# A change to a kernel

A Trainium2 kernel in Tile for eight cores. Each change is traced through the code before it is run; then its result is given, and at the end why.

## The inputs

From the reference program:

~~~python
kernel_name = 'mk_recurrent_d1_jaxref_r4_8e75fa'
~~~

The reference program's inputs, by name, type and shape, before any split over the cores:

~~~text
L0_attn_x: bfloat16 [8, 1024, 256]
L0_attn_Wq: bfloat16 [256, 256]
L0_attn_Wk: bfloat16 [256, 256]
L0_attn_Wv: bfloat16 [256, 256]
L0_attn_Wo: bfloat16 [256, 256]
L0_attn_rel_emb: bfloat16 [32, 16]
L0_ffn_router_weight: bfloat16 [8, 256]
L0_ffn_gate_up_proj: bfloat16 [8, 512, 256]
L0_ffn_down_proj: bfloat16 [8, 256, 256]
~~~

## The kernel

This version passes the check below.

~~~python
from contextlib import ExitStack
import numpy as np
import ml_dtypes
from math import log
import concourse.bass as bass
from concourse import mybir
from concourse.libnrt import PhysicalAddress, logical_to_physical_core_id
from concourse.replica_groups import get_dma_mask_from_physical
F32 = mybir.dt.float32
BF = mybir.dt.bfloat16
I32 = mybir.dt.int32
U32 = mybir.dt.uint32
ACT = mybir.ActivationFunctionType
ALU = mybir.AluOpType
AX = mybir.AxisListType
BFN = ml_dtypes.bfloat16
S, D, H, HD, E, F = 1024, 256, 16, 16, 8, 256
NT = S // 128
NSL = 23
RW = 258
MESH = ("core_a", "core_b", "hbm")
GROUP = [list(range(8))]
SAFE_DOT = (40.0 / 64.0) ** 2
def input_shard_spec():
    return {
        "L0_attn_x": (MESH, None, None),
        "L0_ffn_gate_up_proj": (MESH, None, None),
        "L0_ffn_down_proj": (MESH, None, None),
    }
def _rope_table():
    inv = 1.0 / 10000.0 ** (np.arange(0, HD, 2, dtype=np.float32) / HD)
    fr = np.outer(np.arange(S, dtype=np.float32), inv)
    emb = np.concatenate([fr, fr], -1)
    blk = np.concatenate([np.cos(emb).T, np.sin(emb).T], 0)
    return np.tile(blk, (4, 1)).astype(np.float32)
def _buckets():
    rp = np.arange(256)
    large = 16 + (np.log(np.maximum(rp.astype(np.float32), 1.0) / np.float32(16)) / np.float32(log(8)) * np.float32(16)).astype(np.int32)
    return np.where(rp < 16, rp, np.minimum(large, 31))
def _bias_onehot():
    b = _buckets()
    o = np.zeros((33, 384), np.float32)
    for j in range(383):
        d = j - 127
        if d < 0:
            o[32, j] = 1.0
        else:
            o[b[d], j] += 1.0
            o[31, j] -= 1.0
    return o
def _dupsum():
    r = np.arange(128)
    return ((r[:, None] // 32 == r[None] // 32) & (r[:, None] % 16 == r[None] % 16)).astype(np.float32)
def _bf_consts():
    i = np.eye(128, dtype=np.float32)
    u = np.triu(np.ones((128, 128), np.float32), 1)
    r = np.arange(128) // 16
    return np.concatenate([i, (r[:, None] == r[None]), _dupsum(), u, np.ones((128, 128), np.float32)], 1).astype(BFN)
def _row_ids():
    t = np.arange(NT)[None, :, None] * 128 + np.arange(128)[:, None, None]
    return (t + 1024 * np.arange(2)[None, None, :]).astype(np.int32)
def _small_consts():
    e = np.arange(8, dtype=np.float32)
    t = np.arange(24, dtype=np.float32)
    return np.tile(np.concatenate([e, t])[None], (128, 1)).astype(np.float32)
def kernel(tc, ins, outs):
    nc = tc.nc
    x = ins["L0_attn_x"]
    out = outs[0]
    c_bf = nc.inline_tensor(_bf_consts(), name="c_bf")
    c_rope = nc.inline_tensor(_rope_table(), name="c_rope")
    c_oh = nc.inline_tensor(_bias_onehot().astype(BFN), name="c_bias_onehot")
    c_rid = nc.inline_tensor(_row_ids().reshape(128, 16), name="c_rid")
    c_sm = nc.inline_tensor(_small_consts(), name="c_small")
    eb_dram = nc.dram_tensor("eb_scratch", [16, 384], BF)
    xg_d = nc.dram_tensor("xg_scratch", [NSL * 128, RW], BF)
    y_d = nc.dram_tensor("y_scratch", [2 * S, D], BF)
    tab_d = nc.dram_tensor("bias_scratch", [16, 384], F32)
    PE, AC, DV, PO, SP = (mybir.EngineType.PE, mybir.EngineType.Activation, mybir.EngineType.DVE, mybir.EngineType.Pool, mybir.EngineType.SP)
    with (
        tc.sbuf_pool(name="const", bufs=1) as cp,
        tc.sbuf_pool(name="keep", bufs=1) as kp,
        ExitStack() as work,
    ):
        tp = work.enter_context(tc.sbuf_pool(name="tmp", bufs=2))
        pS = work.enter_context(tc.psum_pool(name="psS", bufs=2))
        pA = work.enter_context(tc.psum_pool(name="psA", bufs=1))
        pM = work.enter_context(tc.psum_pool(name="psM", bufs=3))
        def misc(dt=F32):
            t = pM.tile([128, 512], F32, tag="m")
            return t if dt == F32 else t[:].bitcast(BF)
        xb = kp.tile([128, NT, D], BF, name="xb")
        xr = x[0].rearrange("(t p) d -> p t d", p=128)
        cbf = cp.tile([128, 640], BF, name="cbf")
        ident, own, dup, utri, ones = (cbf[:, i * 128:(i + 1) * 128] for i in range(5))
        wraw = {}
        for nm in ("Wq", "Wk", "Wv", "Wo"):
            wraw[nm] = cp.tile([128, 2, D], BF, name="w_" + nm)
        def loadw(eng, nm):
            eng.dma_start(out=wraw[nm][:], in_=ins["L0_attn_" + nm][:, :].rearrange("(b p) n -> p b n", p=128))
        gu = cp.tile([128, 4, D], BF, name="gu")
        dn = cp.tile([128, 2, F], BF, name="dn")
        rw = cp.tile([E, D], BF, name="rw")
        rope = [cp.tile([128, 512], F32, name="rope%d" % n) for n in range(2)]
        oh = cp.tile([33, 384], BF, name="oh")
        rel = cp.tile([33, H], BF, name="rel")
        sm = cp.tile([128, 32], F32, name="sm")
        rid = cp.tile([128, 16], I32, name="rid")
        fill = cp.tile([128, RW], BF, name="fill")
        xn = kp.tile([128, NT, 2, RW], BF, name="xn", tag="xy")
        KZ = [[kp.tile([128, 4, 512], BF, name="KZ%d%d" % (g, n)) for n in range(2)] for g in range(4)]
        xnT = [kp.tile([128, 2, 512], BF, name="xnT%d" % n) for n in range(2)]
        xnR = [kp.tile([128, 2, 512], BF, name="xnR%d" % n) for n in range(2)]
        QT = [[kp.tile([128, 512], BF, name="QT%d%d" % (g, n)) for n in range(2)] for g in range(4)]
        VA = [kp.tile([128, H, 17], BF, name="VA%d" % t) for t in range(NT)]
        EB = [kp.tile([128, 4, 256], BF, name="EB%d" % g) for g in range(4)]
        wall = kp.tile([128, 8, 1536], BF, name="wall", tag="big")
        wmine = kp.tile([128, 1536], BF, name="wmine")
        G = [kp.tile([128, D], F32, name="G%d" % t) for t in range(NT)]
        ctx = [kp.tile([128, 2, D], BF, name="ctx%d" % i) for i in range(4)]
        ymine = kp.tile([128, NT, D], BF, name="ymine")
        yy_ = []
        mh = kp.tile([128, NT], F32, name="mh")
        nc.vector.memset(rel[:], -1.0e9)
        nc.gpsimd.memset(mh[:], -0.5)
        nc.gpsimd.memset(fill[:], 2.0)
        nc.sync.dma_start(out=xb[:, 0:4, :], in_=xr[:, 0:4, :])
        nc.scalar.dma_start(out=cbf[:], in_=c_bf[:, :])
        loadw(nc.sync, "Wk")
        loadw(nc.scalar, "Wq")
        nc.sync.dma_start(out=rel[0:32, :], in_=ins["L0_attn_rel_emb"][:, :])
        nc.scalar.dma_start(out=oh[:], in_=c_oh[:, :])
        nc.sync.dma_start(out=gu[:], in_=ins["L0_ffn_gate_up_proj"][0].rearrange("(b p) d -> p b d", p=128))
        nc.scalar.dma_start(out=xb[:, 4:8, :], in_=xr[:, 4:8, :])
        nc.sync.dma_start(out=rope[0][:], in_=c_rope[:, 0:512])
        nc.sync.dma_start(out=dn[:], in_=ins["L0_ffn_down_proj"][0].rearrange("(b p) d -> p b d", p=128))
        loadw(nc.scalar, "Wv")
        nc.sync.dma_start(out=rw[:], in_=ins["L0_ffn_router_weight"][:, :])
        nc.sync.dma_start(out=sm[:], in_=c_sm[:, :])
        nc.sync.dma_start(out=rid[:], in_=c_rid[:, :])
        nc.vector.memset(KZ[0][0][:], 0.0)
        nc.vector.memset(KZ[1][0][:], 0.0)
        nc.gpsimd.memset(KZ[2][0][:].bitcast(F32), 0.0)
        nc.gpsimd.memset(KZ[3][0][:].bitcast(F32), 0.0)
        pb = misc()
        nc.tensor.matmul(pb[0:16, 0:384], lhsT=rel[:], rhs=oh[:], start=True, stop=True)
        eb0 = tp.tile([16, 384], BF, name="eb0", bufs=1)
        nc.scalar.activation(eb0[:], pb[0:16, 0:384], ACT.Exp)
        nc.scalar.dma_start(out=eb_dram[:, :], in_=eb0[:])
        tab0 = tp.tile([16, 384], F32, name="tab0", tag="P", bufs=4)
        nc.scalar.copy(tab0[:], pb[0:16, 0:384])
        nc.scalar.dma_start(out=tab_d[:, :], in_=tab0[:])
        def padded(nm):
            wp = cp.tile([128, 2, H, 4, 8], BF, name="p_" + nm)
            wv = wraw[nm][:].rearrange("p b (h u e) -> p b h u e", h=H, u=2)
            for b in range(2):
                if nm == "Wk":
                    nc.scalar.copy(wp[:, b, :, 0:2, :], wv[:, b])
                    nc.scalar.mul(wp[:, b, :, 2, :], wv[:, b, :, 1, :], -1.0)
                    nc.scalar.copy(wp[:, b, :, 3, :], wv[:, b, :, 0, :])
                else:
                    nc.gpsimd.tensor_copy(wp[:, b, :, 0:2, :], wv[:, b])
                    nc.gpsimd.tensor_scalar(wp[:, b, :, 2, :], wv[:, b, :, 1, :], -1.0, 0.0, ALU.mult, ALU.add)
                    nc.gpsimd.tensor_copy(wp[:, b, :, 3, :], wv[:, b, :, 0, :])
            return wp[:].rearrange("p b h u e -> p b (h u e)")
        lnt = {}
        def ln_stats(hf):
            st = tp.tile([128, 4, 6], F32, name="st%d" % hf, bufs=1)
            mv = tp.tile([128, 4, 2], F32, name="mv%d" % hf, bufs=1)
            ve = tp.tile([128, 4], F32, name="ve%d" % hf, bufs=1)
            rstd = tp.tile([128, 4], F32, name="rstd%d" % hf, bufs=1)
            for i in range(4):
                nc.vector.bn_stats(st[:, i, :], xb[:, 4 * hf + i, :])
            for i in range(4):
                nc.vector.bn_aggr(mv[:, i, :], st[:, i, :])
            nc.vector.tensor_scalar(ve[:], mv[:, :, 1], 1e-5, None, ALU.add)
            lnt["pow"] = nc.gpsimd.tensor_tensor(rstd[:], ve[:], mh[:, 0:4], ALU.pow)
            lnt[hf] = (mv, rstd)
        def ln_norm(hf):
            mv, rstd = lnt[hf]
            for i in range(4):
                t = 4 * hf + i
                last = nc.vector.tensor_scalar(xn[:, t, 0, 0:256], xb[:, t, :], mv[:, i, 0:1], rstd[:, i:i + 1], ALU.subtract, ALU.mult)
            return last
        def ln_turn(hf):
            for db in range(2):
                px = misc(BF)
                for i in range(4):
                    nc.tensor.transpose(px[:, i * 128:(i + 1) * 128], xn[:, 4 * hf + i, 0, db * 128:(db + 1) * 128], ident)
                last = nc.vector.tensor_copy(xnT[hf][:, db, :], px[:, 0:512])
            for db in range(2):
                lnt["rev"] = nc.gpsimd.tensor_copy(xnR[hf][:, db, :].rearrange("p (t q) -> p t q", t=4), rev(xnT[hf][:, db, :]))
            return last
        def rev(ap):
            return bass.AP(ap.tensor, ap.offset + 127, [list(ap.ap[0]), [128, 4], [-1, 128]])
        turned = {}
        def qk(g, n):
            pk = misc()
            for b in range(2):
                nc.tensor.matmul(pk[:], lhsT=wkp[:, b, g * 128:(g + 1) * 128], rhs=rev(xnT[n][:, b, :]), start=b == 0, stop=b == 1)
            ka = tp.tile([128, 512], BF, name="ka", tag="kk", bufs=4)
            nc.vector.tensor_tensor(ka[:].rearrange("p (t q) -> p t q", t=4), pk[:].rearrange("p (t q) -> p t q", t=4), rev(rope[n][:]), ALU.mult)
            if n:
                yield
            pq = misc()
            for b in range(2):
                nc.tensor.matmul(pq[:], lhsT=wqp[:, b, g * 128:(g + 1) * 128], rhs=xnT[n][:, b, :], start=b == 0, stop=b == 1)
            turned[g, n] = nc.vector.scalar_tensor_tensor(QT[g][n][:], pq[:], 0.25, rope[n][:], ALU.mult, ALU.mult)
            yield
            pd = misc()
            nc.tensor.matmul(pd[:], lhsT=dup, rhs=ka[:], start=True, stop=True)
            if n == 0 and g < 2:
                for j in range(4):
                    (nc.scalar.copy if j < 2 else nc.vector.tensor_copy)(KZ[g][n][32 * j:32 * j + 32, j, :], pd[32 * j:32 * j + 32, :])
            else:
                kd = tp.tile([128, 512], BF, name="kd", tag="kk", bufs=4)
                nc.scalar.copy(kd[:], pd[:])
                if n:
                    yield
                for j in range(4):
                    nc.sync.dma_start(out=KZ[g][n][32 * j:32 * j + 32, j, :], in_=kd[32 * j:32 * j + 32, :])
            yield
        def vproj(t):
            pv = misc()
            for b in range(2):
                nc.tensor.matmul(pv[:, 0:256], lhsT=xnR[t // 4][:, b, (t % 4) * 128:(t % 4) * 128 + 128], rhs=wraw["Wv"][:, b, :], start=b == 0, stop=b == 1)
            nc.scalar.copy(VA[t][:, :, 0:16], pv[:, 0:256].rearrange("p (h e) -> p h e", h=H))
        S_, A_ = {}, {}
        units = [(qb, g, kt) for g in range(4) for qb in (0, 1) for kt in range(2 * qb + 2)]
        units += [(qb, g, kt) for qb in (2, 3) for g in range(4) for kt in range(2 * qb + 2)]
        def geo(u):
            qb, g, kt = u
            q0 = max(kt * 128, qb * 256)
            return q0, qb * 256 + 256 - q0, q0 - kt * 128
        def scores(i):
            qb, g, kt = units[i]
            q0, w, c0 = geo(units[i])
            s = pS.tile([128, 4, 256], F32, tag="s")
            qo = q0 % 512
            for j in range(4):
                nc.tensor.matmul(s[:, j, 0:w], lhsT=KZ[g][kt // 4][:, j, (kt % 4) * 128:(kt % 4) * 128 + 128], rhs=QT[g][qb // 2][:, qo:qo + w], start=True, stop=True)
            S_[i] = s
        def expo(i):
            qb, g, kt = units[i]
            q0, w, c0 = geo(units[i])
            P = tp.tile([128, 4, 256], BF, tag="P", bufs=4)
            s = S_[i]
            nc.scalar.activation(P[:, :, 0:w], s[:, :, 0:w], ACT.Exp)
            S_[i] = P
        def nearby(i):
            qb, g, kt = units[i]
            q0, w, c0 = geo(units[i])
            P = S_[i]
            if c0 < 256:
                nw = min(256 - c0, w)
                nc.vector.tensor_tensor(P[:, :, 0:nw], P[:, :, 0:nw], EB[g][:, :, c0:c0 + nw], ALU.mult)
        def values(i):
            qb, g, kt = units[i]
            q0, w, c0 = geo(units[i])
            P = S_.pop(i)
            if kt == 0:
                A_[qb, g] = pA.tile([128, 2, 4, 17], F32, tag="acc", name="acc")
            acc = A_[qb, g]
            first = kt == 0
            for qt in range(2):
                qa = qb * 256 + qt * 128
                if qa < q0:
                    continue
                for j in range(4):
                    pvm = nc.tensor.matmul(acc[:, qt, j, :], lhsT=P[:, j, qa - q0: qa - q0 + 128], rhs=VA[kt][:, 4 * g + j, :], start=first, stop=(kt == qb * 2 + qt), skip_group_check=True)
                    first = False
            return pvm
        def norm(i):
            qb, g, kt = units[i]
            if kt != 2 * qb + 1:
                return
            av = tp.tile([128, 2, 4, 17], F32, tag="av")
            nc.vector.tensor_copy(av[:], A_.pop((qb, g))[:])
            rec = tp.tile([128, 2, 4], F32, tag="rec")
            nc.vector.reciprocal(rec[:], av[:, :, :, 16])
            (nc.gpsimd if qb == 2 else nc.vector).tensor_tensor(ctx[qb][:, :, 64 * g:64 * g + 64].rearrange("p t (j e) -> p t j e", j=4), av[:, :, :, 0:16], rec[:].unsqueeze(3).to_broadcast([128, 2, 4, 16]), ALU.mult)
        def final(t):
            qb, qt = t // 2, t % 2
            pcb = misc(BF)
            for b in range(2):
                nc.tensor.transpose(pcb[:, b * 128:(b + 1) * 128], ctx[qb][:, qt, b * 128:(b + 1) * 128], ident)
            yield
            cT = tp.tile([128, 2, 128], BF, tag="cT")
            nc.vector.tensor_copy(cT[:], pcb[:, 0:256].rearrange("p (b q) -> p b q", b=2))
            yield
            ps = misc()
            for b in range(2):
                nc.tensor.matmul(ps[:, 0:256], lhsT=cT[:, b, :], rhs=wraw["Wo"][:, b, :], start=b == 0, stop=b == 1)
            yield
            sg = tp.tile([128, 256], F32, tag="sgf")
            nc.vector.scalar_tensor_tensor(sg[:], ps[:, 0:256], 0.5, G[t][:], ALU.mult, ALU.mult)
            (nc.vector if qb == 3 else nc.gpsimd).tensor_tensor(ymine[:, t, :], sg[:], xb[:, t, :], ALU.add)
            yield
        def wtrans(c):
            pt = misc(BF)
            if c < 2:
                for fb in range(4):
                    nc.tensor.transpose(pt[:, fb * 128:(fb + 1) * 128], gu[:, fb, c * 128:(c + 1) * 128], ident)
            else:
                for fb in range(2):
                    for hb in range(2):
                        nc.tensor.transpose(pt[:, fb * 256 + hb * 128: fb * 256 + hb * 128 + 128], dn[:, hb, fb * 128:(fb + 1) * 128], ident)
            nc.scalar.copy(wmine[:, c * 512:(c + 1) * 512], pt[:, 0:512])
        def spread(c):
            cc.remote_dma_broadcast_einops(wall[:, :, c * 512:(c + 1) * 512], wmine[:, c * 512:(c + 1) * 512], remote_sem=recv, repeat="R p f -> S p R f")
        r1 = lambda shape, dt, nm: tp.tile(shape, dt, name=nm, bufs=1)
        sidx = r1([128, 16], U32, "sidx")
        eti = r1([128, 24], I32, "eti")
        w1 = kp.tile([128, NT], F32, name="w1")
        w2 = kp.tile([128, NT], F32, name="w2")
        sm_one = kp.tile([128, E], F32, name="sm_one")
        nc.gpsimd.memset(sm_one[:], 1.0)
        def router():
            prt = misc(BF)
            rwT = tp.tile([128, 2, E], BF, name="rwT", bufs=1)
            for b in range(2):
                nc.tensor.transpose(prt[:, b * 8:b * 8 + 8], rw[:, b * 128:(b + 1) * 128], ident[0:8, 0:8])
            nc.vector.tensor_copy(rwT[:], prt[:, 0:16].rearrange("p (b e) -> p b e", b=2))
            plg = misc()
            for t in range(NT):
                for b in range(2):
                    nc.tensor.matmul(plg[:, t * 8:t * 8 + 8], lhsT=xnT[t // 4][:, b, (t % 4) * 128:(t % 4) * 128 + 128], rhs=rwT[:, b, :], start=b == 0, stop=b == 1)
            lg = r1([128, NT, E], F32, "lg")
            nc.vector.tensor_copy(lg[:], plg[:, 0:64].rearrange("p (t e) -> p t e", t=NT))
            srt = r1([128, NT, 8], F32, "srt")
            ix = r1([128, NT, 8], U32, "ix")
            for t in range(NT):
                nc.vector.max(srt[:, t, :], lg[:, t, :])
                nc.vector.max_index(ix[:, t, :], srt[:, t, :], lg[:, t, :])
            yield
            ixf = r1([128, NT, 2], F32, "ixf")
            nc.vector.tensor_copy(ixf[:], ix[:, :, 0:2])
            pick = r1([128, NT, 2, E], BF, "pick")
            nc.vector.tensor_tensor(pick[:].rearrange("p t k e -> p (t k) e"), ixf[:].rearrange("p t k -> p (t k)").unsqueeze(2).to_broadcast([128, 16, 8]),
                                    sm[:, 0:8].unsqueeze(1).to_broadcast([128, 16, 8]), ALU.is_equal)
            both = r1([128, NT, E], BF, "both")
            nc.vector.tensor_tensor(both[:], pick[:, :, 0, :], pick[:, :, 1, :], ALU.add)
            yield
            prk = misc()
            rk = prk[:, 0:72].rearrange("p (t e) -> p t e", e=8)
            nc.tensor.matmul(rk[:, 0:8, :], lhsT=utri, rhs=both[:], start=True, stop=False, skip_group_check=True)
            for t in range(NT):
                nc.tensor.matmul(rk[:, t + 1:9, :], lhsT=ones, rhs=both[:, t, :].unsqueeze(1).to_broadcast([128, 8 - t, E]), start=False, stop=t == NT - 1, skip_group_check=True)
            yield
            ni = r1([128, E], I32, "ni")
            nc.vector.tensor_scalar(ni[:], rk[:, 8, :], 127.0, None, ALU.add)
            ns = r1([128, E], I32, "ns")
            nc.vector.tensor_scalar(ns[:], ni[:], 7, None, ALU.logical_shift_right)
            nf = r1([128, E], F32, "nf")
            nc.vector.tensor_copy(nf[:], ns[:])
            end = r1([128, E], F32, "end")
            nc.vector.tensor_tensor_scan(end[:], sm_one[:], nf[:], 0.0, ALU.mult, ALU.add)
            beg = r1([128, E], F32, "beg")
            nc.vector.tensor_tensor(beg[:], end[:], nf[:], ALU.subtract)
            nc.vector.tensor_scalar(beg[:], beg[:], 128.0, None, ALU.mult)
            slot = r1([128, NT, E], F32, "slot")
            nc.vector.tensor_tensor(slot[:], rk[:, 0:8, :], beg[:].unsqueeze(1).to_broadcast([128, NT, E]), ALU.add)
            sel = r1([128, NT, 2, E], F32, "sel")
            nc.vector.tensor_tensor(sel[:], pick[:], slot[:].unsqueeze(2).to_broadcast([128, NT, 2, E]), ALU.mult)
            sid = r1([128, NT, 2], F32, "sid")
            nc.vector.tensor_reduce(sid[:], sel[:], AX.X, ALU.add)
            nc.vector.tensor_copy(sidx[:], sid[:].rearrange("p t k -> p (t k)"))
            yield
            cmpt = r1([128, 24, E], F32, "cmpt")
            nc.vector.tensor_tensor(cmpt[:], end[:].unsqueeze(1).to_broadcast([128, 24, E]), sm[:, 8:32].unsqueeze(2).to_broadcast([128, 24, E]), ALU.is_le)
            etf = r1([128, 24], F32, "etf")
            nc.vector.tensor_reduce(etf[:], cmpt[:], AX.X, ALU.add)
            nc.vector.tensor_scalar(eti[:], etf[:], 7.0, None, ALU.min)
            dd = r1([128, NT], F32, "dd")
            nc.vector.tensor_tensor(dd[:], srt[:, :, 1], srt[:, :, 0], ALU.subtract)
            ee = r1([128, NT], F32, "ee")
            nc.scalar.activation(ee[:], dd[:], ACT.Exp)
            wden = r1([128, NT], F32, "wden")
            nc.vector.tensor_scalar(wden[:], ee[:], 2.0, 2.0, ALU.mult, ALU.add)
            nc.vector.reciprocal(w1[:], wden[:])
            nc.vector.tensor_tensor(w2[:], w1[:], ee[:], ALU.mult)
        def scatter():
            scat = []
            for t in range(NT):
                for k in range(2):
                    i = nc.gpsimd.indirect_dma_start(
                        out=xg_d[:, :], out_offset=bass.IndirectOffsetOnAxis(ap=sidx[:, 2 * t + k:2 * t + k + 1], axis=0),
                        in_=xn[:, t, k, :], in_offset=None)
                    for p in scat:
                        tc.declare_no_dep(i.ins, p.ins, reason="slots are distinct")
                    scat.append(i)
            return scat[-1]
        xgs_, wst_, xgT_, pg_, hT_, py_ = {}, {}, {}, {}, {}, {}
        def moe_rows(p):
            nn = min(2, NSL - 2 * p)
            xgs = tp.tile([128, 2, RW], BF, tag="xgs", bufs=6)
            nc.sync.dma_start(out=xgs[:, 0:nn, :], in_=xg_d[256 * p:256 * p + 128 * nn, :].rearrange("(s p) d -> p s d", p=128))
            xgs_[p] = xgs
        def moe_load(ti):
            if ti >= NSL:
                return
            wst = tp.tile([128, 1536], BF, tag="wst", bufs=6)
            er = nc.sync.value_load(eti[0:1, ti:ti + 1], min_val=0, max_val=7)
            nc.sync.dma_start(out=wst[:], in_=wall[:, bass.ds(er, 1), :].rearrange("p o f -> p (o f)"))
            wst_[ti] = wst
        def moe_xt(ti):
            if ti >= NSL:
                return
            nn = min(2, NSL - ti)
            pt = misc(BF)
            for i in range(nn):
                for db in range(2):
                    nc.tensor.transpose(pt[:, (2 * i + db) * 128:(2 * i + db) * 128 + 128], xgs_[ti // 2][:, i, db * 128:(db + 1) * 128], ident)
            xgT = tp.tile([128, 4, 128], BF, tag="xgT", bufs=2)
            nc.vector.tensor_copy(xgT[:, 0:2 * nn, :], pt[:, 0:256 * nn].rearrange("p (i q) -> p i q", q=128))
            xgT_[ti // 2] = xgT
        def moe_gu(ti):
            pg = misc()
            wst, xgT = wst_[ti], xgT_[ti // 2]
            for fb in range(4):
                for b in range(2):
                    nc.tensor.matmul(pg[:, fb * 128:(fb + 1) * 128], lhsT=wst[:, b * 512 + fb * 128: b * 512 + fb * 128 + 128], rhs=xgT[:, 2 * (ti % 2) + b, :], start=b == 0, stop=b == 1)
            th = tp.tile([128, 256], BF, tag="th", bufs=2)
            nc.scalar.activation(th[:], pg[:, 0:256], ACT.Tanh, scale=0.5)
            pg_[ti] = (pg, th)
        def moe_act(ti):
            pg, th = pg_.pop(ti)
            ga = tp.tile([128, 256], F32, tag="ga", bufs=2)
            nc.vector.scalar_tensor_tensor(ga[:], th[:], 1.0, pg[:, 0:256], ALU.add, ALU.mult)
            hT = tp.tile([128, 2, 128], BF, tag="hT", bufs=4)
            nc.vector.tensor_tensor(hT[:].rearrange("p b q -> p (b q)"), ga[:], pg[:, 256:512], ALU.mult)
            hT_[ti] = hT
        yscat = []
        def moe_down(ti):
            if ti % 2 == 0:
                py_[ti // 2] = misc()
            py = py_[ti // 2]
            hT, wst = hT_.pop(ti), wst_.pop(ti)
            o = 256 * (ti % 2)
            for fb in range(2):
                nc.tensor.matmul(py[:, o:o + 256], lhsT=hT[:, fb, :], rhs=wst[:, 1024 + fb * 256:1024 + fb * 256 + 256], start=fb == 0, stop=fb == 1)
        def moe_out(pr):
            nn = min(2, NSL - 2 * pr)
            ysb = tp.tile([128, 2, D], BF, tag="ysb", bufs=3)
            nc.vector.tensor_copy(ysb[:, 0:nn, :], py_.pop(pr)[:, 0:256 * nn].rearrange("p (i d) -> p i d", i=nn))
            for i in range(nn):
                w = nc.gpsimd.indirect_dma_start(
                    out=y_d[:, :], out_offset=bass.IndirectOffsetOnAxis(ap=xgs_[pr][:, i, 256:258].bitcast(U32), axis=0),
                    in_=ysb[:, i, :], in_offset=None, bounds_check=2 * S - 1, oob_is_err=False)
                for p in yscat:
                    tc.declare_no_dep(w.ins, p.ins, reason="rows are distinct")
                yscat.append(w)
        def readback():
            yy_.append(kp.tile([128, 2, NT, D], BF, name="yy", tag="xy"))
            yy = yy_[0]
            for t in range(0, NT, 2):
                for k in range(2):
                    nc.sync.dma_start(out=yy[:, k, t:t + 2], in_=y_d[k * S + t * 128:k * S + t * 128 + 256, :].rearrange("(t p) d -> p t d", p=128))
        z_ = {}
        def mix0(t):
            z1 = tp.tile([128, D], F32, name="z1", tag="kk", bufs=4)
            nc.gpsimd.tensor_scalar(z1[:], yy_[0][:, 0, t, :], w1[:, t:t + 1], 0.0, ALU.mult, ALU.add)
            z_[t] = z1
        def mix1(t):
            z = tp.tile([128, D], F32, tag="z", bufs=4)
            nc.vector.scalar_tensor_tensor(z[:], yy_[0][:, 1, t, :], w2[:, t:t + 1], z_[t][:], ALU.mult, ALU.add)
            z_[t] = z
        def mixt(t):
            tz = tp.tile([128, D], F32, tag="tz", bufs=4)
            nc.scalar.activation(tz[:], z_[t][:], ACT.Tanh, scale=0.5)
            z_[t] = (z_[t], tz)
        def mix2(t):
            z, tz = z_.pop(t)
            nc.vector.scalar_tensor_tensor(G[t][:], tz[:], 1.0, z[:], ALU.add, ALU.mult)
        bad = kp.tile([1, 1], I32, name="bad")
        def guard():
            tab1 = tp.tile([16, 256], F32, name="tab1", tag="kk", bufs=4)
            nc.sync.dma_start(out=tab1[:], in_=tab_d[:, 127:383])
            yield
            pgm = misc()
            for i, nm in enumerate(("Wq", "Wk")):
                for c in range(2):
                    for b in range(2):
                        wb = wraw[nm][:, b, c * 128:(c + 1) * 128]
                        nc.tensor.matmul(pgm[:, (2 * i + c) * 128:(2 * i + c) * 128 + 128], lhsT=wb, rhs=wb, start=b == 0, stop=b == 1)
            yield
            rs = tp.tile([128, 5], F32, name="rs", bufs=1)
            nc.vector.memset(rs[:], 0.0)
            for i in range(2):
                gm = tp.tile([128, 2, 128], F32, name="gm", tag="kk", bufs=4)
                nc.vector.tensor_tensor(gm[:], pgm[:, 256 * i:256 * i + 256].rearrange("p (i q) -> p i q", i=2), own.unsqueeze(1).to_broadcast([128, 2, 128]), ALU.mult)
                nc.vector.tensor_reduce(rs[:, 2 * i:2 * i + 2], gm[:], AX.X, ALU.add, apply_absolute_value=True)
            nc.vector.tensor_reduce(rs[0:16, 4:5], tab1[:], AX.X, ALU.max, apply_absolute_value=True)
            yield
            mx = tp.tile([1, 5], F32, name="mx", bufs=1)
            nc.gpsimd.tensor_reduce(mx[:], rs[:], AX.C, ALU.max)
            ok = tp.tile([1, 4], F32, name="ok", bufs=1)
            for i in range(2):
                nc.gpsimd.tensor_scalar(ok[:, i:i + 1], mx[:, 2 * i:2 * i + 1], mx[:, 2 * i + 1:2 * i + 2], 0.0, ALU.max, ALU.add)
            nc.gpsimd.tensor_tensor(ok[:, 2:3], ok[:, 0:1], ok[:, 1:2], ALU.mult)
            nc.gpsimd.tensor_scalar(ok[:, 2:3], ok[:, 2:3], SAFE_DOT, 0.0, ALU.is_lt, ALU.add)
            nc.gpsimd.tensor_scalar(ok[:, 3:4], mx[:, 4:5], 20.0, 0.0, ALU.is_lt, ALU.add)
            nc.gpsimd.tensor_tensor(ok[:, 2:3], ok[:, 2:3], ok[:, 3:4], ALU.mult)
            nc.gpsimd.tensor_scalar(bad[:], ok[:, 2:3], -1.0, 1.0, ALU.mult, ALU.add)
            yield
        ln_stats(0)
        wkp = padded("Wk")
        with tc.issue_after(lnt["pow"].ins):
            wqp = padded("Wq")
        def ebload(g):
            return nc.sync.dma_start(out=EB[g][:], in_=bass.AP(eb_dram, 384 * 4 * g, [[1, 128], [384, 4], [1, 256]]))
        nc.sync.dma_start(out=xg_d[:, :].rearrange("(s p) d -> p s d", p=128), in_=fill[:].unsqueeze(1).to_broadcast([128, NSL, RW]))
        ebload(0)
        ebload(1)
        ebload(2)
        ebload(3)
        nc.sync.dma_start(out=rope[1][:], in_=c_rope[:, 512:1024])
        loadw(nc.sync, "Wo")
        for t in range(NT):
            nc.gpsimd.memset(VA[t][:, :, 16:17], 1.0)
        def run(gen):
            for _ in gen:
                pass
        last = ln_norm(0)
        with tc.issue_after(last.ins):
            ln_stats(1)
        last = ln_turn(0)
        flipped = lnt["rev"]
        wtrans(0)
        run(qk(0, 0))
        wtrans(1)
        wtrans(2)
        vproj(0)
        vproj(1)
        with tc.issue_after(turned[0, 0].ins):
            ln_norm(1)
        ln_turn(1)
        with tc.issue_after(flipped.ins):
            for g in range(4):
                nc.gpsimd.memset(KZ[g][1][:].bitcast(F32), 0.0)
        N = len(units)
        HALF = 24
        gate = None
        with tc.collective(replica_groups=GROUP, shared_outs=[wall[:]], sems=1) as cc:
            (recv,) = cc.sems
            for c in range(3):
                spread(c)
            for i in range(HALF):
                if i == 1:
                    run(qk(1, 0))
                    for t in range(NT):
                        nc.gpsimd.tensor_copy(xn[:, t, 1, 0:256], xn[:, t, 0, 0:256])
                        nc.gpsimd.tensor_copy(xn[:, t, :, 256:258].bitcast(I32), rid[:, 2 * t:2 * t + 2].unsqueeze(2))
                if i == 2:
                    vproj(2)
                    vproj(3)
                    run(router())
                if i == 2:
                    run(qk(2, 0))
                if i == 6:
                    last = scatter()
                if i == 6:
                    run(qk(3, 0))
                if i == 8:
                    cc.wait_inc(recv, 48, acquire=[wall[:]])
                if 10 <= i < 16:
                    moe_load(i - 10)
                if i == 13:
                    run(qk(0, 1))
                if i == 17:
                    run(qk(1, 1))
                if i == 20:
                    vproj(4)
                    vproj(5)
                scores(i)
                expo(i)
                nearby(i)
                gate = values(i)
                norm(i)
        yall = kp.tile([128, 4, 8, 2 * D], BF, name="yall", tag="big")
        outv = out[:, :, :].rearrange("r (t p) d -> t p r d", p=128)
        ships = ExitStack()
        cc_ = []
        def ship(qb):
            if not cc_:
                cc_.append(ships.enter_context(tc.collective(replica_groups=GROUP, shared_outs=[yall[:]], sems=4)))
            for arm in tc.SwitchCoreId([PO], n=128):
                me = arm.logical % 8
                dst = logical_to_physical_core_id(arm.logical - me, arm.node_id_4)
                pa = PhysicalAddress.from_phys(dst, node_id=arm.node_id_4)
                mask = get_dma_mask_from_physical(arm.pa.phys, dst)
                inc[me] = bin(mask).count("1")
                cc_[0].remote_dma(yall[:, qb, me], ymine[:, 2 * qb:2 * qb + 2, :].rearrange("p t d -> p (t d)"), remote_sem=cc_[0].sems[qb], pid=pa.pnc, routing_id=pa.rid, dma_engine_mask=mask)
        inc = {}
        def land(qb):
            for arm in tc.SwitchCoreId([PO, SP], n=128):
                if arm.logical % 8 == 0:
                    cc_[0].wait_inc(cc_[0].sems[qb], sum(inc.values()), acquire=[yall[:, qb]])
                    for t in range(2):
                        nc.sync.dma_start(out=outv[2 * qb + t], in_=yall[:, qb, :, t * D:(t + 1) * D])
        NP = (NSL + 1) // 2
        dv = {}
        def at(step, eng, f, *a):
            dv.setdefault((step, eng), []).append((f, a))
        def moe_down2(p):
            if 2 * p + 1 < NSL:
                moe_down(2 * p + 1)
        for g in range(2, 4):
            q1 = qk(g, 1)
            q0 = 2 * g - 4
            at(q0, "pe", next, q1)
            at(q0, "pe2", next, q1)
            at(q0 + 2, "pe", next, q1)
            at(q0 + 3, "sp", next, q1)
        at(0, "pe", vproj, 6)
        at(1, "pe", vproj, 7)
        B0 = 6
        for p in range(NP):
            b = B0 + 2 * p
            at(b - 1, "pe", moe_xt, 2 * p)
            at(b - 4, "sp", moe_rows, p)
            if p >= 3:
                at(b - 2, "sp", moe_load, 2 * p)
                at(b - 1, "sp", moe_load, 2 * p + 1)
            at(b, "pe", moe_gu, 2 * p)
            at(b + 1, "dv", moe_act, 2 * p)
            at(b + 3, "pe2", moe_down, 2 * p)
            if 2 * p + 1 < NSL:
                at(b + 1, "pe", moe_gu, 2 * p + 1)
                at(b + 2, "dv", moe_act, 2 * p + 1)
                at(b + 3, "pe2", moe_down, 2 * p + 1)
            at(b + 4, "dv0", moe_out, p)
        b = B0 + 2 * NP + 3
        at(b, "sp", readback)
        m0 = b + 6
        fin = {t: final(t) for t in range(NT)}
        for t in range(NT):
            u = m0 + t // 2
            at(u - 1, "dv", mix0, t)
            at(u, "dv", mix1, t)
            at(u, "pe", mixt, t)
            at(u + 1, "dv", mix2, t)
            if t < 6:
                u = m0 + 1 + t
                for k, e in enumerate(("pe", "dv", "pe", "dv")):
                    at(u + (k + 1) // 2, e, next, fin[t])
                if t % 2:
                    at(u + 3, "po", ship, t // 2)
                    at(u + 9, "po", land, t // 2)
        gd = guard()
        at(46, "sp", next, gd)
        at(48, "pe", next, gd)
        at(49, "dv", next, gd)
        at(50, "po", next, gd)
        def do(step, eng):
            for f, a in dv.get((step, eng), ()):
                f(*a)
        with tc.manual_schedule(engines={PE, AC, DV, PO, SP}):
            for st_ in range(-4, 0):
                for e in ("sp", "dv", "pe"):
                    do(st_, e)
            scores(HALF)
            M = N - HALF
            for k in range(M + 2):
                i = HALF + k
                do(k, "sp")
                if k + 1 < M:
                    scores(i + 1)
                do(k, "dv0")
                do(k, "dv")
                if k < M:
                    expo(i)
                do(k, "pe")
                if k >= 2:
                    values(i - 2)
                do(k, "pe2")
                if 1 <= k <= M:
                    nearby(i - 1)
                if k >= 2:
                    norm(i - 2)
                do(k, "po")
            last = max(q for q, _ in dv)
            for q in range(M + 2, last + 1):
                for e in ("sp", "dv", "pe", "po"):
                    do(q, e)
            for _ in range(4):
                for t in (6, 7):
                    next(fin[t])
            ship(3)
            flag = nc.values_load(bad[0:1, 0:1], min_val=0, max_val=1)
            land(3)
            ships.close()
        work.close()
        def exact():
            with (
                tc.sbuf_pool(name="xtmp", bufs=2) as xp,
                tc.psum_pool(name="xps", bufs=2) as qS,
                tc.psum_pool(name="xpt", bufs=1) as qT,
                tc.psum_pool(name="xpm", bufs=2) as qM,
            ):
                tb = xp.tile([128, H, 256], F32, name="tb", bufs=1)
                nc.sync.dma_start(out=tb[:], in_=bass.AP(tab_d, 0, [[1, 128], [384, H], [1, 256]]))
                for t in range(NT):
                    w = 128 * (t + 1)
                    cx = xp.tile([128, D], BF, tag="cx")
                    for h in range(H):
                        g, j = h // 4, h % 4
                        s = qS.tile([128, 1024], F32, tag="s")
                        for n in range(t // 4 + 1):
                            e = min(w, 512 * n + 512)
                            nc.tensor.matmul(s[:, 512 * n:e], lhsT=QT[g][t // 4][:, (t % 4) * 128:(t % 4) * 128 + 128], rhs=KZ[g][n][:, j, 0:e - 512 * n], start=True, stop=True)
                        sf = xp.tile([128, 1024], F32, tag="sf")
                        if t > 1:
                            nc.scalar.copy(sf[:, 0:w - 256], s[:, 0:w - 256])
                        if t > 0:
                            nc.vector.tensor_tensor(sf[:, w - 256:w - 128], s[:, w - 256:w - 128], tb[:, h, 128:256], ALU.add)
                        nc.vector.tensor_tensor(sf[:, w - 128:w], s[:, w - 128:w], tb[:, h, 0:128], ALU.add)
                        nm = xp.tile([128, 1], F32, tag="nm")
                        nc.vector.tensor_reduce(nm[:], sf[:, 0:w], AX.X, ALU.max, negate=True)
                        pe = xp.tile([128, 1024], BF, tag="pe")
                        nc.scalar.activation(pe[:, 0:w], sf[:, 0:w], ACT.Exp, bias=nm[:])
                        pt = qT.tile([128, 1024], BF, tag="pt")
                        for k in range(t + 1):
                            nc.tensor.transpose(pt[:, k * 128:(k + 1) * 128], pe[:, k * 128:(k + 1) * 128], ident)
                        pv = xp.tile([128, 1024], BF, tag="pv")
                        nc.vector.tensor_copy(pv[:, 0:w], pt[:, 0:w])
                        acc = qM.tile([128, 512], F32, tag="m")
                        for k in range(t + 1):
                            nc.tensor.matmul(acc[:, 0:17], lhsT=pv[:, k * 128:(k + 1) * 128], rhs=VA[k][:, h, :], start=k == 0, stop=k == t)
                        rc = xp.tile([128, 1], F32, tag="rc")
                        nc.vector.reciprocal(rc[:], acc[:, 16:17])
                        nc.vector.tensor_scalar(cx[:, 16 * h:16 * h + 16], acc[:, 0:16], rc[:], None, ALU.mult)
                    pc = qM.tile([128, 512], F32, tag="m")
                    pcb = pc[:].bitcast(BF)
                    for b in range(2):
                        nc.tensor.transpose(pcb[:, b * 128:(b + 1) * 128], cx[:, b * 128:(b + 1) * 128], ident)
                    cT = xp.tile([128, 2, 128], BF, tag="cT")
                    nc.vector.tensor_copy(cT[:], pcb[:, 0:256].rearrange("p (b q) -> p b q", b=2))
                    ps = qM.tile([128, 512], F32, tag="m")
                    for b in range(2):
                        nc.tensor.matmul(ps[:, 0:256], lhsT=cT[:, b, :], rhs=wraw["Wo"][:, b, :], start=b == 0, stop=b == 1)
                    sg = xp.tile([128, 256], F32, tag="sg")
                    nc.vector.scalar_tensor_tensor(sg[:], ps[:, 0:256], 0.5, G[t][:], ALU.mult, ALU.mult)
                    nc.vector.tensor_tensor(ymine[:, t, :], sg[:], xb[:, t, :], ALU.add)
                with tc.collective(replica_groups=GROUP, shared_outs=[yall[:]], sems=1) as cx_:
                    for qb in range(4):
                        cx_.remote_dma_broadcast_einops(yall[:, qb], ymine[:, 2 * qb:2 * qb + 2, :].rearrange("p t d -> p (t d)"), remote_sem=cx_.sems[0], repeat="R p f -> S p R f")
                    cx_.wait_inc(cx_.sems[0], 64, acquire=[yall[:]])
                for qb in range(4):
                    for t in range(2):
                        nc.sync.dma_start(out=outv[2 * qb + t], in_=yall[:, qb, :, t * D:(t + 1) * D])
        with tc.If(flag != 0):
            exact()
~~~

## The check

Each version is built for the chip and then run in the instruction-level simulator with its race detector on. The run must end, and the outputs must be finite and agree with the reference within bounds. A version can fail by a data race, a semaphore race, a deadlock, NaN or inf, wrong values, a read of memory that it has not written, or a refusal by the build. The simulator fills memory that was never written with NaN and refuses most reads of bytes that still belong to an earlier tile. Tile gives a tile its slot at its first write; tiles of one tag take their slots in the order in which the code first writes them, while other ready work may be reordered; a deadlock over slots is found when the kernel is built.

## Change 1, to the kernel above

~~~diff
--- before.py
+++ after.py
@@ -238,7 +238,7 @@
             s = pS.tile([128, 4, 256], F32, tag="s")
             qo = q0 % 512
             for j in range(4):
-                nc.tensor.matmul(s[:, j, 0:w], lhsT=KZ[g][kt // 4][:, j, (kt % 4) * 128:(kt % 4) * 128 + 128], rhs=QT[g][qb // 2][:, qo:qo + w], start=True, stop=True)
+                nc.tensor.matmul(s[:, j, 0:w], lhsT=KZ[g][kt // 4][32 * j:32 * j + 32, j, (kt % 4) * 128:(kt % 4) * 128 + 128], rhs=QT[g][qb // 2][32 * j:32 * j + 32, qo:qo + w], start=True, stop=True)
             S_[i] = s
         def expo(i):
             qb, g, kt = units[i]
~~~

### Trace

1. The single hunk is in `scores(i)`. `lhsT` goes from all 128 partitions of `KZ[g][kt // 4][:, j, ...]` to partitions `32 * j:32 * j + 32`. `rhs` goes from all 128 partitions of `QT[g][qb // 2]` to the same 32. The destination `s[:, j, 0:w]` (tag "s", pool `pS`, bufs=2), the flags, the loop and the readers are unchanged. No semaphore, tag or size changes.

2. Are the values kept? `KZ[g][n]` is memset to 0.0, and only `KZ[g][n][32 * j:32 * j + 32, j, :]` is then written, from `pd` or through `kd`. In column block j, every partition outside 32j..32j+31 is therefore zero. The dropped 96 rows contributed zero times QT. The 32-row product is the same score, so no value fault arises here.

3. Is every byte read already written? The new reads are subsets of the old ones. QT is written over all 128 partitions by the `scalar_tensor_tensor` in `qk`. The KZ block is written by the copies or DMAs named in step 2. Tile still sees the overlaps, so the waits on those writers remain.

4. Are the operands legal? Both start at partition 0, 32, 64 or 96, with K=32 each and matching starts. The stationary operand has 128 columns. For unit (0,0,0), `q0`=0 and `w`=256; for kt=1, `q0`=128 and `w`=128; for the last unit (3,3,7), `q0`=896, `w`=128, `qo`=384. The moving slice stays within 512 columns. Output partitions 0..127 use column position 0. The Trainium skill's TensorE page allows row positions 0/32/64/96, so the shapes are accepted.

5. What does K=32 change in the machine? Before, each matmul occupied all four row groups, so one followed another through the same array rows. Now j=0,1,2,3 occupy row groups 0, 32, 64, 96. The TensorE page states that matmuls on distinct row groups run concurrently, starting about 4 ns apart. They still start and end in program order, but their streams overlap in time.

6. Where do the four outputs land? `s` is [128, 4, 256] F32, 4096 bytes per partition, two 2 KiB banks. `s[:, 0, :]` is bytes 0..1023 and `s[:, 1, :]` bytes 1024..2047: both in the first bank. `s[:, 2, :]` and `s[:, 3, :]` share the second. Each output covers all 128 partitions, hence all four quadrants of its bank.

7. Is a bank written by two row tiles at once? On the first trip, j=0 (rows 0..31) streams 256 columns into bank 0. Directly behind it j=1 (rows 32..63) streams 256 columns into the same bank and quadrants. Nothing lies between them but the next weight load, which may also be pulled ahead when row groups differ. The pair j=2, j=3 does the same in bank 1. The PSUM page says different row tiles cannot access one bank at the same time, that software must synchronise them, and that the collision raises an error even for disjoint columns.

8. Does anything order the pair? Tile gives two TensorE instructions within a tensor queue order only, and that is named as insufficient across row tiles, with each row tile needing its own PSUM tile. Here one tile holds two row tiles per bank. No semaphore wait is placed between j=0 and j=1, as both are TensorE instructions on one queue. The middle unit (2,1,3), with `q0`=512 and `w`=256, repeats it. The last unit has `w`=128 at offsets 0 and 1024 bytes, the same bank again.

9. Do the flags add a fault? Each matmul has start=True, which clears the bank's written-bits, not its data. Each output is a single-matmul group, so nothing accumulates afterwards. `expo(i)` reads `s` and waits for the matmuls, so the reader is ordered.

10. Other places: `exact()` still uses full 128-row operands and the zero padding, so it is untouched. Space and slot order are unchanged, which leaves no deadlock or space fault.

11. Ranking: values, reads, shapes and slots hold. The fault is two unordered TensorE writes from different row tiles into one PSUM bank, met at the very first `scores(0)` and at every unit after. The forecast is a failure by a PSUM bank conflict; what remains uncertain is how strictly the simulator's detector models row-tile overlap.

Verdict before the run: it fails with a data race (chance of passing: 14 in 100).

### Result

The version failed with a data race.

~~~text
concourse.bass_interp.WorkerRaceCondition: Worker process crashed during simulation: 1 (exit code 1), 2 (exit code 1), 3 (exit code 1), 4 (exit code 1), 5 (exit code 1), 6 (exit code 1), 7 (exit code 1), 8 (exit code 1)
Worker 1 raised bass_rust.PsumBankConflict: PSUM bank conflict (core 0): PE WRITE(s_357) and the earlier PE WRITE(s_357) both use PSUM bank 0, partitions 0-31, and nothing orders them: the earlier instruction is PE instruction #54 and engine PE is only synchronized with PE instructions through #36. PSUM collision: two Tensor Engine matmuls from different row tiles (stationary operands at SBUF partitions 0 and 32, tiling mode 32x128) write the same PSUM bank quadrant (partitions 0-127 and 0-127) without ordering. The PE array runs different row tiles of one tiling mode concurrently; on trn2 thi [cut]
Prior Instruction I-358 :  PE Matmult out=[dt.float32@s_357_set:[[1024, 128], [1, 256]]] in=[dt.bfloat16@QT00_141_set:[[512, 32], [1, 256]], dt.bfloat16@KZ00_129_set:[[2048, 32], [1, 128]]] start_tensor_calc=True stop_tensor_calc=True tile_size=(32, 128) tile_position=(0, 0) ldweights=False  layer=timed_kernel
Current Instruction I-359 :  PE Matmult out=[dt.float32@s_357_set+256:[[1024, 128], [1, 256]]] in=[dt.bfloat16@QT00_141_set+16384:[[512, 32], [1, 256]], dt.bfloat16@KZ00_129_set+66048:[[2048, 32], [1, 128]]] start_tensor_calc=True stop_tensor_calc=True tile_size=(32, 128) tile_position=(32, 0) ldweights=False  layer=timed_kernel
Prior Instruction Traceback:
File "kernel.py", line 575, in kernel
scores(i)
File "kernel.py", line 241, in scores
nc.tensor.matmul(s[:, j, 0:w], lhsT=KZ[g][kt // 4][32 * j:32 * j + 32, j, (kt % 4) * 128:(kt % 4) * 128 + 128], rhs=QT[g][qb // 2][32 * j:32 * j + 32, qo:qo + w], start=True, stop=True)
~~~

## Trying a fix

Steps 7 and 8 found this. The message's s_357 is that tile; I-358 at tile position (0, 0) is j=0, and I-359 at (32, 0), output +256, is j=1, both in bank 0. A repair can leave one row tile per bank; 64-row tiles do.

~~~diff
--- before.py
+++ after.py
@@ -239,5 +239,6 @@
             qo = q0 % 512
             for j in range(4):
-                nc.tensor.matmul(s[:, j, 0:w], lhsT=KZ[g][kt // 4][32 * j:32 * j + 32, j, (kt % 4) * 128:(kt % 4) * 128 + 128], rhs=QT[g][qb // 2][32 * j:32 * j + 32, qo:qo + w], start=True, stop=True)
+                r = 64 * (j // 2)
+                nc.tensor.matmul(s[:, j, 0:w], lhsT=KZ[g][kt // 4][r:r + 64, j, (kt % 4) * 128:(kt % 4) * 128 + 128], rhs=QT[g][qb // 2][r:r + 64, qo:qo + w], start=True, stop=True)
             S_[i] = s
         def expo(i):
~~~

Heads 0 and 1 now use rows 0..63 and fill the first bank; heads 2 and 3 use rows 64..127 and fill the second. Each bank, in both slots of tag "s", sees one row tile. The 32 extra rows of each KZ block are zeros, so the scores stay the same. No space or count changes. The remaining risk is a second hazard between the 64-row tiles and neighbouring matmuls, which looks small. Chance of passing: 90 in 100.

The patched version passed the check.

The pass confirms that the 64-row tiles keep the outputs within bounds and leave the detector nothing to report; the patched version was not run on a chip. The patch cures the fault: it adds no wait, and each bank of `s` has one row tile. That is one form of repair and not the only one: two row tiles may also write the same bank if a wait orders the second write after the first. It gives up part of the change: two row tiles of 64 rows instead of four of 32, so heads 0 and 1 share a row tile, as do heads 2 and 3.

## Why change 1 failed

The rule that decides the case is on the Trainium skill's PSUM page: different row tiles may not write one bank and quadrant at the same time, and software has to order them. PE queue order does not. Before the change the 128-row operands took every row group, so there was one row tile only. The fault is real on a chip too: the page gives error 1004 at four or more fp32 columns per matmul, and here `w` is 128 or 256.

The trace in hindsight. The forecast was right, and steps 5 to 8 decided it. Step 11 left open how strictly the detector models row-tile overlap; the run settles that it reports the first pair in `scores(i)`. Step 2's argument, that the rows left out hold zeros, rests on printed memsets and copies. The failing run stopped before testing it; the patched version, which drops 64 of those rows per head, passed with it, while the cut to 32 rows stays untested.

To carry over. When a matmul's operands are cut to fewer partitions to pack the array, list each row tile's output bank: two row tiles of one tiling mode may not write the same PSUM bank and quadrant without a wait or an explicit drain between them, even in disjoint columns and in program order.
